# A change to a kernel

A Trainium2 kernel in raw Bass. Each change is traced through the code before it is run; then its result is given, and at the end why.

## The inputs

From the reference program:

~~~python
kernel_name = 'mk_decoder_postln_d2_seqx_r4_54d250'
~~~

The reference program's inputs, by name, type and shape:

~~~text
x: float32 [4, 1024, 256]
ctx_768: float32 [4, 77, 192]
L0_attn_w_attn: float32 [256, 768]
L0_attn_b_attn: float32 [768]
L0_attn_la_attn: float32 [256, 16]
L0_attn_lb_attn: float32 [16, 768]
L0_attn_w_proj: float32 [256, 256]
L0_attn_b_proj: float32 [256]
L0_attn_la_proj: float32 [256, 16]
L0_attn_lb_proj: float32 [16, 256]
L0_attn_kv_scale: float32 []
L0_attn_kv_zero_point: float32 []
L0_xattn_Wq: float32 [256, 256]
L0_xattn_bq: float32 [256]
L0_xattn_Wk: float32 [192, 256]
L0_xattn_bk: float32 [256]
L0_xattn_Wv: float32 [192, 256]
L0_xattn_bv: float32 [256]
L0_xattn_Wo: float32 [256, 256]
L0_xattn_bo: float32 [256]
L0_ffn_w1: float32 [1024, 256]
L0_ffn_conv_w: float32 [1024, 1, 3]
L0_ffn_conv_b: float32 [1024]
L0_ffn_w2: float32 [256, 1024]
L1_attn_A: float32 [64]
L1_attn_B_w: float32 [64, 256]
L1_attn_B_b: float32 [64]
L1_attn_C_w: float32 [256, 64]
L1_attn_C_b: float32 [256]
L1_attn_D_w: float32 [256, 256]
L1_attn_D_b: float32 [256]
L1_xattn_Wq: float32 [256, 1024]
L1_xattn_Wk: float32 [192, 1024]
L1_xattn_Wv: float32 [192, 1024]
L1_xattn_Wo: float32 [1024, 256]
L1_xattn_bo: float32 [256]
L1_ffn_ln1_g: float32 [256]
L1_ffn_ln1_b: float32 [256]
L1_ffn_w1: float32 [1024, 256]
L1_ffn_b1: float32 [1024]
L1_ffn_ln2_g: float32 [1024]
L1_ffn_ln2_b: float32 [1024]
L1_ffn_w2: float32 [256, 1024]
L1_ffn_b2: float32 [256]
~~~

## The kernel

This version passes the check below. Parts that the changes do not touch are left out, as marked.

~~~python
from contextlib import ExitStack
import numpy as np
import concourse.bass as bass
from concourse import mybir
from concourse.alu_op_type import AluOpType as ALU
F32 = mybir.dt.float32
BF16 = mybir.dt.bfloat16
ACT = mybir.ActivationFunctionType
AX = mybir.AxisListType
B, S, D = 4, 1024, 256
P = 128
NT = B * S // P
NC = S // P
KD = D // P
H0, DH0 = 16, 16
NCTX, DC = 77, 192
HID = 1024
KH = HID // P
STATE = 64
RANK = 16
LORA_SCALE = 2.0
SC = H0 * NCTX
VR, VN = 112, SC // 112
BANK = 512
MAGIC = 1.5 * 2.0 ** 23
# ... lines 26 to 30 left out
class Stage:
    def __init__(self, nc, name):
        self.nc, self.name, self.held = nc, name, []
    def sems(self, names):
        got = [self.nc.alloc_semaphore(f"{self.name}_{n}") for n in names.split()]
        self.held += got
        return got
    def slots(self, name, n):
        return self.sems(" ".join(f"{name}{u}" for u in range(n)))
    def end(self):
        self.nc.all_engine_barrier()
        self.nc.clear_and_free_semaphores(self.held)
        self.nc.all_engine_barrier()
def decoder(nc, A, out):
    V, G, C, T, SP = nc.vector, nc.gpsimd, nc.scalar, nc.tensor, nc.sync
    top = ExitStack()
    def sb(ctx, name, shape, dt=F32):
        return ctx.enter_context(nc.sbuf_tensor(name, shape, dt))
    def ring(ctx, name, n, shape, dt=F32):
        return [sb(ctx, f"{name}{u}", shape, dt) for u in range(n)]
    PS = top.enter_context(nc.psum_tensor("PS", [P, 8 * BANK], F32))
    def bank(i, n=1):
        return PS[:, i * BANK:(i + n) * BANK]
    X = sb(top, "X", [P, NT, D])
    ident = sb(top, "ident", [P, P])
    identb = sb(top, "identb", [P, P], BF16)
    ones = sb(top, "ones", [P, P])
# ... lines 58 to 63 left out
    def row(name):
        return A[name].partition_broadcast(P)
# ... lines 66 to 70 left out
    class Norm:
        def __init__(self, st, ctx, name, width, n=4):
            self.n, self.k, self.w = n, -(-width // BANK), min(BANK, width)
            self.six = ring(ctx, f"{name}_six", n, [P, 2, 6])
            self.mv, self.ve = ring(ctx, f"{name}_mv", n, [P, 2]), ring(ctx, f"{name}_ve", n, [P, 1])
            self.rs = ring(ctx, f"{name}_rs", n, [P, 1])
            self.stats_done, self.aggr_done, self.ve_done, self.rstd_done = st.sems(
                f"{name}_stats {name}_aggr {name}_ve {name}_rstd")
# ... lines 79 to 96 left out
    class Quant:
        def __init__(self, st, ctx, name, n=4):
            self.n = n
            self.amax, self.qs = ring(ctx, f"{name}_amax", n, [P, 1]), ring(ctx, f"{name}_qs", n, [P, 1])
            self.max_done, self.level_done, self.inv_done, self.scaled_done = st.sems(
                f"{name}_max {name}_level {name}_inv {name}_scaled")
# ... lines 103 to 118 left out
    st = Stage(nc, "init")
# ... lines 120 to 123 left out
        G.affine_select(out=ident[:, :], in_=ident[:, :], compare_op=ALU.not_equal, fill=1.0,
                        base=0, pattern=[[-1, P]], channel_multiplier=1).then_inc(i_ident, 1)
# ... lines 126 to 144 left out
    def project_qkv():
        ctx, st = ExitStack(), Stage(nc, "qkv")
# ... lines 147 to 163 left out
        def sp():
# ... lines 165 to 287 left out
        def pool():
            for m in range(NB):
                n = 2 * m
                for h in range(KD):
                    G.wait_ge(q32_done, n + h + 1)
                    G.tensor_scalar(QS[:, h, 0, block(m)], q32[(n + h) % 4][:, :], 1.0, 0.0, ALU.mult, ALU.add).then_inc(hi_done, 1)
                for h in range(KD):
                    G.wait_ge(r1_done, n + h + 1)
                    G.tensor_scalar(QS[:, h, 1, block(m)], r1[(n + h) % 4][:, :], 1.0, 0.0, ALU.mult, ALU.add).then_inc(mid_done, 1)
                for g in range(2):
                    G.wait_ge(v_int, n + g + 1)
                    G.tensor_scalar(VS[:, m * 4 + 2 * g:m * 4 + 2 * g + 2, :, 0:DH0],
                                    vt[(n + g) % 4][:, :].rearrange("p (t h d) -> p t h d", t=2, d=DH0),
                                    zp[:, :], kvs[:, 0:1], ALU.subtract, ALU.mult).then_inc(v_out, 1)
# ... lines 302 to 308 left out
    def self_attention():
        ctx, st = ExitStack(), Stage(nc, "attn")
        R, QUADS, PAIRS, BEHIND = 7, NT // 2, NT, 14
# ... lines 312 to 319 left out
        m_zero, m_made, ones_set = st.sems("m_zero m_made ones_set")
# ... lines 321 to 323 left out
        ROWS = [(0, 0, 1, 0), (1, 0, 2, 1), (2, 0, 3, 2), (3, 0, 4, 3), (4, 0, 4, 4), (4, 4, 1, 8),
# ... lines 325 to 341 left out
        def sp():
            def load(i):
                b, half, r0 = heads(i)
# ... lines 345 to 348 left out
                for e in range(2):
                    for j in range(3):
                        rows, of = slice(64 * e + 16 * j, 64 * e + 16 * j + 16), slice(r0 + 16 * e, r0 + 16 * e + 16)
# ... lines 352 to 365 left out
        def pe():
# ... lines 367 to 369 left out
            def maxima(c):
# ... lines 371 to 377 left out
                if i < PAIRS:
                    if n == 0:
                        T.wait_ge(pair_in[i % R], 16 * 12 * (i // R + 1))
                    qt, k0, w, _ = ROWS[n]
                    for e in range(2):
                        u, rows = row_unit(c, e), slice(64 * e, 64 * e + 48)
# ... lines 384 to 386 left out
            def by_key(n, pr):
# ... lines 388 to 391 left out
                u0, cols = key_unit(q, k, pr, 0), [0]
# ... lines 393 to 395 left out
                for at, (kt, q0, w) in zip(cols, KEYS[k]):
                    for e in range(2):
                        if at == 0 and u0 + e >= 3:
                            T.wait_ge(e_done, u0 + e - 2)
                        rows = slice(64 * e, 64 * e + 51)
# ... lines 401 to 409 left out
            def weighted(n, half):
# ... lines 411 to 418 left out
                for kt, q0, w in KEYS[k]:
                    lo, hi = max(at, 2 * half), min(at + w, 2 * half + 2)
                    if lo < hi:
                        first = q0 + lo - at
# ... lines 423 to 457 left out
        def dve():
# ... lines 459 to 484 left out
            def outputs(q, half):
# ... lines 486 to 490 left out
                rows = X[:, :, :].rearrange("p (c b) d -> p b c d", b=B)[:, b, 4 * half:4 * half + 4, 64 * g:64 * g + 64]
# ... lines 492 to 529 left out
        def pool():
# ... lines 531 to 540 left out
            def negated(i):
# ... lines 542 to 553 left out
                G.tensor_tensor(n_[:, :, :], r_[:, :, :], out_[:, :, 1, :], ALU.subtract).then_inc(neg, 1)
                G.wait_ge(neg, 6 * i + 5)
                G.tensor_scalar(out_[:, :, 2, :], n_[:, :, :], 1.0, 0.0, ALU.mult, ALU.add).then_inc(neg, 1)
# ... lines 557 to 560 left out
        sp()
        pe()
        act()
        dve()
# ... lines 565 to 570 stand in the diff
            self.narrow = layer == 0
# ... lines 572 to 576 left out
            self.ctx = ph = ExitStack()
# ... lines 578 to 587 left out
        def prepare(self, act_more):
            self.act_more = act_more
            pre = ExitStack()
            self.ctxT = sb(pre, self.L + "ctxT", [P, 2, B * NCTX])
            self.kT = sb(pre, self.L + "kT", [P, self.nblk, B * NCTX])
            if not self.narrow:
                self.wo = sb(pre, self.L + "wo", [P, self.nblk, D])
            self.keys()
            self.values()
            pre.close()
# ... lines 598 to 603 left out
        def keys(self):
            L, nblk, hb, wdt, dh, narrow = self.L, self.nblk, self.hb, self.wdt, self.dh, self.narrow
            inner, hm, bcol, ctxT, kT = self.inner, self.hm, self.bcol, self.ctxT, self.kT
            st, pre = Stage(nc, L + "keys"), ExitStack()
            ctx_s, wk = sb(pre, L + "ctx", [NCTX, B, DC]), sb(pre, L + "wk", [P, 2, inner])
# ... lines 609 to 614 left out
            ctx_in, w_in, k_in = st.sems("ctx_in w_in k_in")
            zeroed, hm_step, turned, ctxT_done, proj, proj_done = st.sems("zeroed hm turned ctxT proj proj_done")
            wq_tr, wqT0, wqT1, kx_done, m_mm, m_copy0, m_copy1 = st.sems("wq_tr wqT0 wqT1 kx m_mm m_copy0 m_copy1")
            loads = 5 if narrow else 2
            def sp():
                SP.dma_start(ctx_s[:, :, :], A["ctx_768"].rearrange("b k c -> k b c")).then_inc(ctx_in, 16)
                for k, n in cw:
                    SP.dma_start(wk[0:n, k, :], A[L + "Wk"][k * P:k * P + n, :]).then_inc(k_in, 16)
                if narrow:
                    with nc.allow_non_contiguous_dma("three bias vectors"):
                        for i, n in enumerate(("bq", "bk", "bv")):
                            SP.dma_start(bcol[:, i, :], A[L + n].rearrange("(k p) -> p k", p=P)).then_inc(k_in, 16)
                SP.dma_start(wq[:, :, :], A[L + "Wq"].rearrange("(k p) n -> p k n", p=P)).then_inc(w_in, 16)
                SP.dma_start(self.wo[:, :, :], A[L + "Wo"].rearrange("(k p) n -> p k n", p=P)).then_inc(w_in, 16)
                SP.dma_start(self.bo[:, :], row(L + "bo")).then_inc(w_in, 16)
                SP.wait_ge(w_in, 48)
            def pool():
                G.memset(hm[:, :], 1.0).then_inc(hm_step, 1)
                G.wait_ge(hm_step, 1)
                G.affine_select(out=hm[:, :], in_=hm[:, :], compare_op=ALU.is_ge, fill=0.0, base=0,
                                pattern=[[-dh, hb]], channel_multiplier=1).then_inc(hm_step, 1)
                G.wait_ge(hm_step, 2)
                G.affine_select(out=hm[:, :], in_=hm[:, :], compare_op=ALU.is_ge, fill=0.0,
                                base=dh - 1, pattern=[[dh, hb]], channel_multiplier=-1).then_inc(hm_step, 1)
# ... lines 639 to 702 left out
            def act():
                for k, n in cw:
                    C.wait_ge(turned, 1)
                    C.copy(ctxT[0:n, k, :], bank(k)[0:n, 0:B * NCTX]).then_inc(ctxT_done, 1)
                self.act_more(110)
# ... lines 708 to 714 left out
        def values(self):
            L, nblk, wdt, narrow, inner, meets, ctxT, kT, wo = (
                self.L, self.nblk, self.wdt, self.narrow, self.inner, self.meets, self.ctxT, self.kT, self.wo)
            st, pre = Stage(nc, L + "values"), ExitStack()
# ... lines 719 to 727 left out
            def sp():
                for k, n in cw:
                    SP.dma_start(wv[0:n, k, :], A[L + "Wv"][k * P:k * P + n, :]).then_inc(v_in, 16)
# ... lines 731 to 759 left out
            def collect(copy, b, h):
                mine = halves[h][0]
                first, n, w_ = (mine[0][0], len(mine), P) if narrow else (6 * h, min(6, VN - 6 * h), D)
# ... lines 763 to 786 left out
            def act():
                if narrow:
                    for b in range(B):
                        C.wait_ge(v_mm, 2 * b + 2)
                        collect(C.copy, b, 1).then_inc(v_copy1, 1)
                self.act_more(110)
            sp()
            pe()
            dve()
# ... lines 796 to 802 stand in the diff
        wdt, nblk, bo, bcol = x.wdt, x.nblk, x.bo, x.bcol
        cx, oT = ring(ctx, "cx", 2, [P, D]), ring(ctx, "c_oT", 2, [P, D])
        xT, qT, aT = ring(ctx, "d_xT", 2, [P, D]), ring(ctx, "d_qT", 2, [P, D]), ring(ctx, "d_aT", 2, [P, D])
# ... lines 806 to 810 left out
        c_tr, c_oT, c_mm, c_xb, c_y, c_xn = st.sems("c_tr c_oT c_mm c_xb c_y c_xn")
        d_tr, d_xT, d_q, d_qT, d_xb, d_sc, d_clip, d_mx, d_sub, d_exp, d_den, d_rden, d_p, d_ptr, d_pT = st.sems(
            "d_tr d_xT d_q d_qT d_xb d_sc d_clip d_mx d_sub d_exp d_den d_rden d_p d_ptr d_pT")
        d_o, d_aT, d_mm, d_y, d_xn = st.sems("d_o d_aT d_mm d_y d_xn")
# ... lines 815 to 820 stand in the diff
            return a[:, :].unsqueeze(2).broadcast_to([P, H0, NCTX])
# ... lines 822 to 828 stand in the diff
        def pe():
            tb = bank(3)[:, D:2 * D].bitcast(BF16)
            for j in range(LAST + 1):
                e, c, sc, f, o, p = j - 9, j - 1, j - 4, j - 3, j - 6, j - 5
                if on(e):
                    T.wait_ge(e_xq, e + 1)
                    T.wait_ge(d_qT, min(f, NT))
                    if e >= 1:
                        T.wait_ge(e_rsb, e)
                    transposes(eq[e % 2], tb, KD).then_inc(e_tr, 1)
                    T.wait_ge(e_ds, e + 1)
                    T.matmul(bank(3)[:, 0:P], dsc[e % 2][:, :], ident[:, :], start=True, stop=True).then_inc(e_bc, 1)
                if on(c):
# ... lines 842 to 845 left out
                    transposes(X[:, c, :], bank(7), KD).then_inc(c_tr, 1)
                if on(sc):
                    T.wait_ge(d_qT, sc + 1)
                    if sc >= 1:
                        T.wait_ge(d_clip, sc)
                    for c0 in range(0, SC, BANK):
                        end = min(c0 + BANK, SC)
                        for q in range(nblk):
                            a, z = max(c0, q * wdt), min(end, (q + 1) * wdt)
                            if a < z:
# ... lines 856 to 866 stand in the diff
                        T.wait_ge(d_qT, f)
                    if e >= 0:
                        T.wait_ge(e_rsb, e + 1)
                    transposes(X[:, f, :], bank(3), KD).then_inc(d_tr, 1)
# ... lines 871 to 894 left out
                if on(p):
                    T.wait_ge(d_p, p + 1)
                    if p >= 1:
                        T.wait_ge(d_pT, p)
                    for i in range(VN):
                        last = T.transpose(PS[0:VR, 4 * BANK + i * P:4 * BANK + (i + 1) * P], s[p % 4][:, i * VR:(i + 1) * VR], ident[:, :])
                    last.then_inc(d_ptr, 1)
        def dve():
            V.memset(XQ[:, :, :, 0:W:W - 1], 0.0)
            V.memset(RS[:, :, 0:W:W - 1], 0.0)
            for j in range(LAST + 1):
                p, sc, c, q, o = j - 5, j - 4, j - 1, j - 8, j - 6
                if on(p):
                    V.wait_ge(d_exp, p + 1)
                    V.tensor_reduce(den[p % 4][:, :], by_head(s[p % 4][:, :]), AX.X, ALU.add).then_inc(d_den, 1)
                    V.wait_ge(d_den, p + 1)
                    V.reciprocal(den[p % 4][:, :], den[p % 4][:, :]).then_inc(d_rden, 1)
# ... lines 912 to 935 left out
                if on(q):
                    qE.dve_inverse(q)
                    qE.dve_scale(q, et[q % 2][:, :], X[:, q, :])
# ... lines 939 to 943 left out
                if on(o):
# ... lines 945 to 947 left out
                    V.wait_ge(d_y, o + 1)
# ... lines 949 to 954 stand in the diff
                e, c, sc, f, o, p = j - 9, j - 1, j - 4, j - 3, j - 6, j - 5
                if on(e):
                    at = (e // B) * P + 1
                    C.wait_ge(e_bc, e + 1)
                    C.copy(XQ[:, :, e % B, at:at + P], tb[:, 0:D].rearrange("p (k n) -> p k n", k=KD)).then_inc(e_xqT, 1)
                    C.copy(RS[:, e % B, at:at + P], bank(3)[:, 0:P]).then_inc(e_rsb, 1)
# ... lines 961 to 966 stand in the diff
                if on(o):
                    C.wait_ge(d_o, o + 1)
                    C.copy(aT[o % 2][:, :], bank(7)[:, 0:D]).then_inc(d_aT, 1)
                if on(f):
# ... lines 971 to 973 left out
                    for q in range(nblk):
                        last = C.activation(qT[f % 2][:, q * P:(q + 1) * P], bank(3)[:, q * P:(q + 1) * P], ACT.Identity,
                                            bias=bcol[:, 0, q:q + 1], scale=1.0)
                    last.then_inc(d_qT, 1)
                if on(sc):
                    C.wait_ge(d_sub, sc + 1)
                    C.activation(s[sc % 4][:, :], s[sc % 4][:, :], ACT.Exp).then_inc(d_exp, 1)
                if on(p):
                    C.wait_ge(d_ptr, p + 1)
                    if p >= 2:
                        C.wait_ge(d_o, p - 1)
                    C.copy(pT[p % 2][:, :], PS[0:VR, 4 * BANK:4 * BANK + VN * P]).then_inc(d_pT, 1)
        def pool():
            for j in range(LAST + 1):
                p, c, a, f, o = j - 5, j - 1, j, j - 3, j - 6
                if on(p):
                    G.wait_ge(d_rden, p + 1)
                    G.tensor_tensor(by_head(s[p % 4][:, :]), by_head(s[p % 4][:, :]), over_keys(den[p % 4]), ALU.mult).then_inc(d_p, 1)
                if on(a):
                    G.wait_ge(x_in[a % 2], landed(a, 2))
                    G.tensor_tensor(cx[a % 2][:, :], cx[a % 2][:, :], bp[:, :], ALU.add).then_inc(c_xb, 1)
                if on(c):
                    nC.pool_rstd(c)
                if on(f):
                    G.wait_ge(c_xn, f + 1)
                    if f >= 4:
                        G.wait_ge(d_xn, f - 3)
# ... lines 1001 to 1006 stand in the diff
        act()
# ... lines 1008 to 1123 stand in the diff
        tmp, hq, hqT = ring(ctx, "f_tmp", 2, [P, HID]), ring(ctx, "f_hq", 2, [P, HID], BF16), ring(ctx, "f_hqT", 2, [P, HID], BF16)
        y, xT, ds = ring(ctx, "f_y", 2, [P, D]), ring(ctx, "f_xT", 2, [P, D]), ring(ctx, "f_ds", 4, [P, 1])
        conv_in, conv_ready, f_mm, f_h, f_cm, f_cC, f_cL, f_cR, f_silu = st.sems(
            "conv_in conv_ready mm h cm cC cL cR silu")
        f_gtr, f_hq, f_ds, f_hqtr, f_hqT, f_mm2, f_y, f_xn, f_xtr, f_xT, f_bmm = st.sems(
            "gtr hq ds hqtr hqT mm2 y xn xtr xT bmm")
        qF, nF = Quant(st, ctx, "qF"), Norm(st, ctx, "nF", D)
        def on(i):
            return 0 <= i < NT
        def sp():
            with nc.allow_non_contiguous_dma("convolution weights"):
                SP.dma_start(cw[:, :, :], A["L0_ffn_conv_w"].rearrange("(j p) a k -> p j (a k)", p=P)).then_inc(conv_in, 16)
                SP.dma_start(cb[:, :], A["L0_ffn_conv_b"].rearrange("(j p) -> p j", p=P)).then_inc(conv_in, 16)
        def rows(i):
# ... lines 1138 to 1242 left out
        def act():
            for j in range(NT + 3):
                b = j - 1
                if j >= 7:
                    R.act_states(11)
                if on(b):
                    C.wait_ge(f_cR, b + 1)
                    C.activation(g[b % 2][:, :, :], g[b % 2][:, :, :], ACT.Silu).then_inc(f_silu, 1)
                if j >= 7:
                    R.act_states(11)
        def pool():
            for j in range(NT + 3):
                b, d = j - 1, j - 3
                if on(b):
                    if b == 0:
                        G.wait_ge(conv_ready, 1)
                    G.wait_ge(f_h, b + 1)
                    if b >= 2:
                        G.wait_ge(f_cL, b - 1)
                    G.tensor_tensor(c0[b % 2][:, :, :], h[b % 2][:, :, 1:P + 1], cw[:, :, 1:2].broadcast_to([P, KH, P]), ALU.mult).then_inc(f_cm, 1)
                    G.wait_ge(f_cm, b + 1)
                    G.tensor_tensor(c0[b % 2][:, :, :], c0[b % 2][:, :, :], cb[:, :].unsqueeze(2).broadcast_to([P, KH, P]), ALU.add).then_inc(f_cC, 1)
                if on(d):
                    nF.pool_rstd(d)
        sp()
        pe()
        dve()
        act()
# ... lines 1271 to 1277 stand in the diff
        bo = x.bo
        ib, iT = ring(ctx, "i_xb", 2, [P, D]), ring(ctx, "i_xT", 2, [P, D])
# ... lines 1280 to 1282 left out
        i_tr, i_xT, i_mm, i_xb, i_y, i_xn = st.sems("i_tr i_xT i_mm i_xb i_y i_xn")
        d_tr, d_xT, d_xb, d_sc, d_mx, d_sub, d_exp, d_den, d_rden, d_p, d_ptr, d_pT, d_mm, d_y, d_xn = st.sems(
# ... lines 1285 to 1296 stand in the diff
                if on(c):
                    if c >= 6:
                        T.wait_ge(d_y, c - 5)
                    elif c >= 1:
                        T.wait_ge(i_y, c)
                    transposes(X[:, c, :], bank(7), KD).then_inc(i_tr, 1)
                if on(sc):
                    T.wait_ge(d_xT, sc + 1)
                    if sc >= 1:
                        T.wait_ge(d_sub, sc)
                    for c0 in range(0, SC, BANK):
                        end = min(c0 + BANK, SC)
                        for k in range(KD):
                            last = T.matmul(PS[:, c0:end], xT[sc % 2][:, k * P:(k + 1) * P], x.M[:, k, sc % B, c0:end],
                                            start=k == 0, stop=k == KD - 1)
                    last.then_inc(d_sc, 1)
                if on(c):
                    T.wait_ge(i_xT, c + 1)
                    rows = slice(64 * (c % 2), 64 * (c % 2) + 64)
                    for k in range(KD):
                        T.matmul(bank(7)[:, 0:D], iT[c % 2][:, k * P:(k + 1) * P], R.DwT[:, k, :], start=k == 0, stop=False)
# ... lines 1318 to 1323 stand in the diff
                        T.wait_ge(d_xT, f)
                    transposes(X[:, f, :], bank(3), KD).then_inc(d_tr, 1)
                if on(o):
# ... lines 1327 to 1330 left out
                        T.wait_ge(d_y, o)
                    for i in range(VN):
# ... lines 1333 to 1338 stand in the diff
                        T.wait_ge(d_pT, p)
                    for i in range(VN):
                        last = T.transpose(PS[0:VR, 4 * BANK + i * P:4 * BANK + (i + 1) * P], s[p % 4][:, i * VR:(i + 1) * VR], ident[:, :])
                    last.then_inc(d_ptr, 1)
        def dve():
            for j in range(LAST + 1):
                p, sc, c, o = j - 5, j - 4, j - 1, j - 6
                if on(p):
                    V.wait_ge(d_exp, p + 1)
                    V.tensor_reduce(den[p % 4][:, :], by_head(s[p % 4][:, :]), AX.X, ALU.add).then_inc(d_den, 1)
                    V.wait_ge(d_den, p + 1)
                    V.reciprocal(den[p % 4][:, :], den[p % 4][:, :]).then_inc(d_rden, 1)
# ... lines 1351 to 1361 left out
                if on(c):
# ... lines 1363 to 1365 left out
                    nI.dve_apply(c, X[:, c, :], ib[c % 2][:, :]).then_inc(i_xn, 1)
                if on(o):
# ... lines 1368 to 1370 left out
                    V.wait_ge(d_y, o + 1)
# ... lines 1372 to 1377 stand in the diff
                R.act_states(6)
                if on(c):
                    C.wait_ge(i_tr, c + 1)
                    C.copy(iT[c % 2][:, :], bank(7)[:, 0:D]).then_inc(i_xT, 1)
                if on(f):
# ... lines 1383 to 1385 left out
                    C.copy(xT[f % 2][:, :], bank(3)[:, 0:D]).then_inc(d_xT, 1)
                R.act_states(6)
# ... lines 1388 to 1393 stand in the diff
                        C.wait_ge(d_mm, p - 1)
                    C.copy(pT[p % 2][:, :], PS[0:VR, 4 * BANK:4 * BANK + VN * P]).then_inc(d_pT, 1)
        def pool():
            for j in range(LAST + 1):
                p, c, a, f, o = j - 5, j - 1, j, j - 3, j - 6
                if on(p):
                    G.wait_ge(d_rden, p + 1)
                    G.tensor_tensor(by_head(s[p % 4][:, :]), by_head(s[p % 4][:, :]), over_keys(den[p % 4]), ALU.mult).then_inc(d_p, 1)
                if on(c):
                    nI.pool_rstd(c)
                if on(a):
                    if a >= 2:
                        G.wait_ge(i_xn, a - 1)
                    G.tensor_tensor(ib[a % 2][:, :], X[:, a, :], R.cd[:, :], ALU.add).then_inc(i_xb, 1)
                if on(f):
                    G.wait_ge(i_xn, f + 1)
                    if f >= 4:
                        G.wait_ge(d_xn, f - 3)
# ... lines 1412 to 1417 stand in the diff
        pool()
# ... lines 1419 to 1430 stand in the diff
        up, down = sb(ctx, "j_up", [P, 1]), sb(ctx, "j_down", [P, 1])
# ... lines 1432 to 1434 left out
        h, hn = ring(ctx, "j_h", 3, [P, HID]), ring(ctx, "j_hn", 3, [P, HID])
        t2, hqT = ring(ctx, "j_t2", 2, [P, HID]), ring(ctx, "j_hqT", 2, [P, HID], BF16)
        y, xn = ring(ctx, "j_y", 2, [P, D]), ring(ctx, "j_xn", 4, [P, D])
        vec_in, consts, j_ln, j_lg, j_lb, j_xb, j_ds, j_tr, j_xqT, j_mm, j_h, j_gelu = st.sems(
            "vec_in consts ln lg lb xb ds tr xqT mm h gelu")
        j_l2g, j_l2b, j_t2, j_ds2, j_hqtr, j_hqT, j_mm2, n_y, n_xn = st.sems(
# ... lines 1441 to 1446 left out
        def sp():
            for d, n in ((g1_, "ln1_g"), (b1_, "ln1_b"), (g2_, "ln2_g"), (b2_, "ln2_b"), (bh, "b1"), (bo, "b2")):
                SP.dma_start(d[:, :], row("L1_ffn_" + n)).then_inc(vec_in, 16)
            for i in range(NT):
                SP.wait_ge(n_xn, i + 1)
                SP.dma_start(out_rows[tokens(i), :], xn[i % 4][:, :]).then_inc(out_st[i % 4], 16)
            for u in range(4):
                SP.wait_ge(out_st[u], 16 * (NT // 4))
# ... lines 1455 to 1566 left out
        def pool():
            G.wait_ge(vec_in, 96)
            for j in range(NT + 6):
# ... lines 1570 to 1582 left out
                if on(a):
                    G.wait_ge(j_lg, a + 1)
                    G.tensor_tensor(l1[a % 4][:, :], l1[a % 4][:, :], b1_[:, :], ALU.add).then_inc(j_lb, 1)
        sp()
# ... lines 1587 to 1590 left out
        st.end()
        ctx.close()
    project_qkv()
    self_attention()
    qkv.close()
# ... lines 1596 to 1607 stand in the diff
          "L0_attn_b_proj", "L0_attn_la_proj", "L0_attn_lb_proj", "L0_attn_kv_scale", "L0_attn_kv_zero_point",
          "L0_xattn_Wq", "L0_xattn_bq", "L0_xattn_Wk", "L0_xattn_bk", "L0_xattn_Wv", "L0_xattn_bv", "L0_xattn_Wo",
          "L0_xattn_bo", "L0_ffn_w1", "L0_ffn_conv_w", "L0_ffn_conv_b", "L0_ffn_w2", "L1_attn_A", "L1_attn_B_w",
          "L1_attn_B_b", "L1_attn_C_w", "L1_attn_C_b", "L1_attn_D_w", "L1_attn_D_b", "L1_xattn_Wq", "L1_xattn_Wk",
          "L1_xattn_Wv", "L1_xattn_Wo", "L1_xattn_bo", "L1_ffn_ln1_g", "L1_ffn_ln1_b", "L1_ffn_w1", "L1_ffn_b1",
          "L1_ffn_ln2_g", "L1_ffn_ln2_b", "L1_ffn_w2", "L1_ffn_b2"]
# ... lines 1614 to 1628 left out
~~~

## The check

Each version is built for the chip and then run in the instruction-level simulator with its race detector on. The run must end, and the outputs must be finite and agree with the reference within bounds. A version can fail by a data race, a semaphore race, a deadlock, NaN or inf, wrong values, a read of memory that it has not written, or a refusal by the build. The simulator fills memory that was never written with NaN and refuses most reads of bytes that still belong to an earlier tile. The race detector takes semaphore waits and drains, with what follows from them, as order. Queue order serves between TensorE's matmuls and transposes, except in the row-tile case below; on another engine it does not order a compute instruction's write after an earlier compute instruction's read, whatever the distance. It also counts as data races, when nothing orders them, two engines on one PSUM bank and 32-partition quadrant, reads included; two matmuls from different row tiles of one tiling mode into one bank and quadrant; and two Pool instructions in which different Q7 cores both read or both write the same 16 partitions, the cores being counted from each operand's start partition. A wait on an engine's compute instruction covers its earlier compute instructions. Most reads of SBUF or PSUM bytes last written under another tensor's name are refused, padding included.

## Change 1, to the kernel above

~~~diff
--- before.py
+++ after.py
@@ -565,6 +565,140 @@
         pool()
         st.end()
         ctx.close()
+    class Ternary:
+        def __init__(self, ctx, name, dram, rows, cols):
+            self.name, self.dram, self.rows, self.cols = name, dram, rows, cols
+            self.wT = sb(ctx, name, [P, cols // P, rows], BF16)
+            self.scale = sb(ctx, name + "_scale", [P, 1])
+        def host(self, st, ctx, first, raw, rounded, behind=None):
+            self.first, self.raw, self.wb, self.behind = first, raw, rounded, behind
+            self.part, self.sum, self.inv = (sb(ctx, f"{self.name}_{x}", [P, 1]) for x in ("part", "sum", "inv"))
+            n = self.name
+            self.w_in, self.summed, self.scaled, self.inv_done, self.low, self.high, self.wb_done, self.turned, self.copied = st.sems(
+                f"{n}_in {n}_summed {n}_scaled {n}_inv {n}_low {n}_high {n}_wb {n}_turned {n}_copied")
+        def half(self, store, u):
+            flat = store[:, :].rearrange("p (h n) -> p h n", h=2)
+            return flat[:, u, :]
+        def sp(self):
+            if self.behind:
+                SP.wait_ge(self.behind.wb_done, 2)
+            SP.dma_start(self.raw[:, :].rearrange("p (k n) -> p k n", n=self.cols),
+                         self.dram.rearrange("(k p) n -> p k n", p=P)).then_inc(self.w_in, 16)
+        def dve(self, s):
+            k = s - self.first
+            if k == 0:
+                V.wait_ge(self.w_in, 16)
+                V.tensor_reduce(self.part[:, :], self.raw[:, :], AX.X, ALU.add, apply_absolute_value=True).then_inc(self.summed, 1)
+            if k == 2:
+                V.wait_ge(self.copied, 1)
+                V.tensor_scalar(self.scale[:, :], self.sum[:, :], 1.0 / (self.rows * self.cols), 1e-5, ALU.mult, ALU.max).then_inc(self.scaled, 1)
+                V.wait_ge(self.scaled, 1)
+                V.reciprocal(self.inv[:, :], self.scale[:, :]).then_inc(self.inv_done, 1)
+        def pool(self, s):
+            k = s - self.first - 3
+            if k in (0, 1):
+                G.wait_ge(self.inv_done, 1)
+                G.tensor_scalar(self.half(self.raw, k), self.half(self.raw, k), self.inv[:, :], 1.0, ALU.mult, ALU.min).then_inc(self.high, 1)
+            if k in (2, 3):
+                G.wait_ge(self.high, k - 1)
+                G.tensor_scalar(self.half(self.raw, k - 2), self.half(self.raw, k - 2), -1.0, MAGIC, ALU.max, ALU.add).then_inc(self.low, 1)
+            if k in (4, 5):
+                G.wait_ge(self.low, k - 3)
+                if self.behind:
+                    G.wait_ge(self.behind.turned, 5)
+                G.tensor_scalar(self.half(self.wb, k - 4), self.half(self.raw, k - 4), MAGIC, None, ALU.subtract).then_inc(self.wb_done, 1)
+        def pe(self, s):
+            k = s - self.first
+            if k == 1:
+                T.wait_ge(self.summed, 1)
+                T.matmul(bank(3)[:, 0:1], ones[:, :], self.part[:, :], start=True, stop=True).then_inc(self.turned, 1)
+            if 10 <= k < 14:
+                T.wait_ge(self.wb_done, 2)
+                tb, kr = bank(3)[:, 0:D].bitcast(BF16), self.rows // P
+                for i in range(4):
+                    c, r = divmod(4 * (k - 10) + i, kr)
+                    last = T.transpose(tb[:, i * P:(i + 1) * P], self.wb[:, r * self.cols + c * P:r * self.cols + (c + 1) * P], identb[:, :])
+                last.then_inc(self.turned, 1)
+        def pe_free(self, s):
+            k = s - self.first
+            if k == 1:
+                T.wait_ge(self.copied, 1)
+            if 10 <= k < 14:
+                T.wait_ge(self.copied, k - 8)
+        def act(self, s):
+            k = s - self.first
+            if k == 1:
+                C.wait_ge(self.turned, 1)
+                C.copy(self.sum[:, :], bank(3)[:, 0:1]).then_inc(self.copied, 1)
+            if 10 <= k < 14:
+                C.wait_ge(self.turned, k - 8)
+                C.copy(self.wT[:, :, :].rearrange("p a b -> p (a b)")[:, (k - 10) * BANK:(k - 9) * BANK],
+                       bank(3)[:, 0:D].bitcast(BF16)).then_inc(self.copied, 1)
+    class Recurrence:
+        def __init__(self, ctx):
+            self.BU = self.ST = sb(ctx, "ST", [P, 2, S])
+            self.aexp, self.bb = sb(ctx, "aexp", [P, 1]), sb(ctx, "bb", [P, 1])
+            self.BwT, self.CwT = sb(ctx, "BwT", [P, KD, STATE]), sb(ctx, "CwT", [P, D])
+            self.DwT, self.cd = sb(ctx, "DwT", [P, KD, D]), sb(ctx, "cd", [P, D])
+            self.zero = sb(ctx, "zero", [P, 1])
+            self.st, self.t = Stage(nc, "rec"), 0
+            self.fed, self.step = self.st.sems("fed step")
+        def act_states(self, n):
+            for t in range(self.t, min(S, self.t + n)):
+                if t % P == 0:
+                    C.wait_ge(self.fed, B * (t // P) + B)
+                for m in range(2):
+                    if t:
+                        C.wait_ge(self.step, 2 * t - 1 + m)
+                    C.activation(self.ST[:, m, t:t + 1], self.ST[:, m, t - 1:t] if t else self.zero[:, :], ACT.Tanh,
+                                 bias=self.BU[:, m, t:t + 1], scale=self.aexp[:, :]).then_inc(self.step, 1)
+            self.t = min(S, self.t + n)
+        def host(self, st, ctx, first):
+            self.first = first
+            self.bw, self.cwt = sb(ctx, "bw", [STATE, D]), sb(ctx, "cwt", [P, KD, 2, STATE])
+            self.dw, self.db = sb(ctx, "dw", [P, KD, D]), sb(ctx, "db", [P, D])
+            self.w_in, self.turned, self.copied = st.sems("rec_in rec_turned rec_copied")
+        def sp(self):
+            for h in range(2):
+                rows = slice(64 * h, 64 * h + 64)
+                SP.dma_start(self.aexp[rows, :], A["L1_attn_A"].rearrange("(n a) -> n a", a=1)).then_inc(self.w_in, 16)
+                SP.dma_start(self.bb[rows, :], A["L1_attn_B_b"].rearrange("(n a) -> n a", a=1)).then_inc(self.w_in, 16)
+                SP.dma_start(self.cwt[:, :, h, :], A["L1_attn_C_w"].rearrange("(k p) n -> p k n", p=P)).then_inc(self.w_in, 16)
+            SP.dma_start(self.bw[:, :], A["L1_attn_B_w"]).then_inc(self.w_in, 16)
+            SP.dma_start(self.dw[:, :, :], A["L1_attn_D_w"].rearrange("(k p) n -> p k n", p=P)).then_inc(self.w_in, 16)
+            SP.dma_start(self.cd[:, :], row("L1_attn_C_b")).then_inc(self.w_in, 16)
+            SP.dma_start(self.db[:, :], row("L1_attn_D_b")).then_inc(self.w_in, 16)
+        def dve(self, s):
+            if s == self.first:
+                V.memset(self.zero[:, :], 0.0)
+                V.wait_ge(self.w_in, 160)
+                V.tensor_add(self.cd[:, :], self.cd[:, :], self.db[:, :])
+        def pe(self, s):
+            k, to = s - self.first, bank(3)[:, 0:D]
+            if 0 <= k < 4:
+                T.wait_ge(self.w_in, 160)
+                for i in range(KD):
+                    if k == 0:
+                        last = T.transpose(to[:, i * STATE:(i + 1) * STATE], self.bw[:, i * P:(i + 1) * P], ident[0:STATE, 0:STATE])
+                    elif k == 1:
+                        last = T.transpose(to[:, i * P:(i + 1) * P], self.cwt[:, i, :, :].rearrange("p a n -> p (a n)"), ident[:, :])
+                    else:
+                        last = T.transpose(to[:, i * P:(i + 1) * P], self.dw[:, i, (k - 2) * P:(k - 1) * P], ident[:, :])
+                last.then_inc(self.turned, 1)
+        def pe_free(self, s):
+            if 0 <= s - self.first < 4:
+                T.wait_ge(self.copied, s - self.first + 1)
+        def act(self, s):
+            k, of = s - self.first, bank(3)[:, 0:D]
+            if 0 <= k < 4:
+                C.wait_ge(self.turned, k + 1)
+                if k == 0:
+                    C.activation(self.aexp[:, :], self.aexp[:, :], ACT.Exp)
+                    C.copy(self.BwT[:, :, :], of[:, 0:P].rearrange("p (k n) -> p k n", k=KD)).then_inc(self.copied, 1)
+                elif k == 1:
+                    C.copy(self.CwT[:, :], of).then_inc(self.copied, 1)
+                else:
+                    C.copy(self.DwT[:, k - 2, :], of).then_inc(self.copied, 1)
     class Cross:
         def __init__(self, layer):
             self.L = f"L{layer}_xattn_"
@@ -796,7 +930,7 @@
             act()
             st.end()
             pre.close()
-    def cross_layer0(XQ, RS):
+    def cross_layer0(XQ, RS, w1, w2, R):
         x = Cross(0)
         x.prepare(lambda n: None)
         ctx, st = x.ctx, Stage(nc, "cross0")
@@ -815,6 +949,10 @@
         e_xq, e_ds, e_tr, e_bc, e_xqT, e_rsb, e_zero = st.sems("e_xq e_ds e_tr e_bc e_xqT e_rsb e_zero")
         nC, nD, qE = Norm(st, ctx, "nC", D), Norm(st, ctx, "nD", D), Quant(st, ctx, "qE")
         LAST = NT + 9
+        raw, rounded = sb(ctx, "f_raw", [P, KH * D]), sb(ctx, "f_rounded", [P, KH * D], BF16)
+        w1.host(st, ctx, 2, raw, rounded)
+        w2.host(st, ctx, 17, raw, rounded, w1)
+        R.host(st, ctx, 32)
         def by_head(a):
             return a.rearrange("p (h k) -> p h k", h=H0)
         def over_keys(a):
@@ -822,7 +960,11 @@
         def on(i):
             return 0 <= i < NT
         def sp():
+            w1.sp()
+            R.sp()
             for i in range(NT):
+                if i == 16:
+                    w2.sp()
                 if i >= 2:
                     SP.wait_ge(c_xn, i - 1)
                 SP.dma_start(cx[i % 2][:, :], x_rows[tokens(i), :]).then_inc(x_in[i % 2], 16)
@@ -856,11 +998,21 @@
                                 last = T.matmul(PS[:, a:z], qT[sc % 2][:, q * P:(q + 1) * P],
                                                 x.KX[:, q, sc % B, a - q * wdt:z - q * wdt], start=True, stop=True)
                     last.then_inc(d_sc, 1)
+                if e >= 0:
+                    T.wait_ge(e_rsb, min(e + 1, NT))
+                if f >= 1:
+                    T.wait_ge(d_qT, min(f, NT))
+                w1.pe(j)
+                w2.pe(j)
+                R.pe(j)
                 if on(c):
                     T.wait_ge(c_oT, c + 1)
                     for k in range(KD):
                         last = T.matmul(bank(7)[:, 0:D], oT[c % 2][:, k * P:(k + 1) * P], wp[:, k, :], start=k == 0, stop=k == KD - 1)
                     last.then_inc(c_mm, 1)
+                w1.pe_free(j)
+                w2.pe_free(j)
+                R.pe_free(j)
                 if on(f):
                     T.wait_ge(c_xn, f + 1)
                     if f >= 1:
@@ -949,6 +1101,9 @@
                     nD.dve_stats(o, xb[o % 4])
                     nD.dve_moments(o)
                     nD.dve_apply(o, X[:, o, :], xb[o % 4][:, :]).then_inc(d_xn, 1)
+                w1.dve(j)
+                w2.dve(j)
+                R.dve(j)
         def act():
             tb = bank(3)[:, D:2 * D].bitcast(BF16)
             for j in range(LAST + 1):
@@ -961,6 +1116,9 @@
                 if on(c):
                     C.wait_ge(c_tr, c + 1)
                     C.copy(oT[c % 2][:, :], bank(7)[:, 0:D]).then_inc(c_oT, 1)
+                w1.act(j)
+                w2.act(j)
+                R.act(j)
                 if on(f):
                     C.wait_ge(d_tr, f + 1)
                     C.copy(xT[f % 2][:, :], bank(3)[:, 0:D]).then_inc(d_xT, 1)
@@ -1001,6 +1159,8 @@
                     G.tensor_tensor(xb[f % 4][:, :], X[:, f, :], bo[:, :], ALU.add).then_inc(d_xb, 1)
                 if on(o):
                     nD.pool_rstd(o)
+                w1.pool(j)
+                w2.pool(j)
         sp()
         pe()
         dve()
@@ -1008,116 +1168,8 @@
         pool()
         st.end()
         ctx.close()
-    class Ternary:
-        def __init__(self, ctx, name, dram, rows, cols):
-            self.name, self.dram, self.rows, self.cols = name, dram, rows, cols
-            self.wT = sb(ctx, name, [P, cols // P, rows], BF16)
-            self.scale = sb(ctx, name + "_scale", [P, 1])
-        def prepare(self):
-            name, rows, cols, wT, scale = self.name, self.rows, self.cols, self.wT, self.scale
-            kr, kc = rows // P, cols // P
-            pre, st = ExitStack(), Stage(nc, name)
-            w, wb = sb(pre, name + "_w", [P, kr, cols]), sb(pre, name + "_wb", [P, kr, cols], BF16)
-            part, inv = sb(pre, name + "_part", [P, 1]), sb(pre, name + "_inv", [P, 1])
-            w_in, summed, total, step, rounded, turned, copied = st.sems("w_in summed total step rounded turned copied")
-            def sp():
-                SP.dma_start(w[:, :, :], self.dram.rearrange("(k p) n -> p k n", p=P)).then_inc(w_in, 16)
-            def dve():
-                V.wait_ge(w_in, 16)
-                V.tensor_reduce(part[:, :], w[:, :, :], AX.XY, ALU.add, apply_absolute_value=True).then_inc(summed, 1)
-                V.wait_ge(total, 1)
-                V.tensor_scalar(scale[:, :], bank(0)[:, 0:1], 1.0 / (rows * cols), 1e-5, ALU.mult, ALU.max).then_inc(step, 1)
-                V.wait_ge(step, 1)
-                V.reciprocal(inv[:, :], scale[:, :]).then_inc(step, 1)
-                V.wait_ge(step, 2)
-                V.tensor_scalar(w[:, :, :], w[:, :, :], inv[:, :], 1.0, ALU.mult, ALU.min).then_inc(step, 1)
-                V.wait_ge(step, 3)
-                V.tensor_scalar(w[:, :, :], w[:, :, :], -1.0, MAGIC, ALU.max, ALU.add).then_inc(step, 1)
-                V.wait_ge(step, 4)
-                V.tensor_scalar(wb[:, :, :], w[:, :, :], MAGIC, None, ALU.subtract).then_inc(rounded, 1)
-                for c in range(kc):
-                    V.wait_ge(turned, c + 1)
-                    V.tensor_copy(wT[:, c, :], bank(c % 8).bitcast(BF16)[:, 0:rows]).then_inc(copied, 1)
-            def pe():
-                T.wait_ge(summed, 1)
-                T.matmul(bank(0)[:, 0:1], ones[:, :], part[:, :], start=True, stop=True).then_inc(total, 1)
-                T.wait_ge(rounded, 1)
-                for c in range(kc):
-                    tb = bank(c % 8).bitcast(BF16)
-                    for r in range(kr):
-                        last = T.transpose(tb[:, r * P:(r + 1) * P], wb[:, r, c * P:(c + 1) * P], identb[:, :])
-                    last.then_inc(turned, 1)
-            sp()
-            dve()
-            pe()
-            st.end()
-            pre.close()
-    class Recurrence:
-        def __init__(self, ctx):
-            self.ST, self.BU = sb(ctx, "ST", [P, 2, S]), sb(ctx, "BU", [P, 2, S])
-            self.aexp, self.bb = sb(ctx, "aexp", [P, 1]), sb(ctx, "bb", [P, 1])
-            self.BwT, self.CwT = sb(ctx, "BwT", [P, KD, STATE]), sb(ctx, "CwT", [P, D])
-            self.DwT, self.cd = sb(ctx, "DwT", [P, KD, D]), sb(ctx, "cd", [P, D])
-            self.zero = sb(ctx, "zero", [P, 1])
-            self.st, self.t = Stage(nc, "rec"), 0
-            self.fed, self.step = self.st.sems("fed step")
-        def act_states(self, n):
-            for t in range(self.t, min(S, self.t + n)):
-                if t % P == 0:
-                    C.wait_ge(self.fed, B * (t // P) + B)
-                for m in range(2):
-                    if t:
-                        C.wait_ge(self.step, 2 * t - 1 + m)
-                    C.activation(self.ST[:, m, t:t + 1], self.ST[:, m, t - 1:t] if t else self.zero[:, :], ACT.Tanh,
-                                 bias=self.BU[:, m, t:t + 1], scale=self.aexp[:, :]).then_inc(self.step, 1)
-            self.t = min(S, self.t + n)
-        def prepare(self):
-            pre, st = ExitStack(), Stage(nc, "recpre")
-            bw, cwt = sb(pre, "bw", [STATE, D]), sb(pre, "cwt", [P, KD, 2, STATE])
-            dw, db = sb(pre, "dw", [P, KD, D]), sb(pre, "db", [P, D])
-            in_, turned = st.sems("in turned")
-            def sp():
-                for h in range(2):
-                    rows = slice(64 * h, 64 * h + 64)
-                    SP.dma_start(self.aexp[rows, :], A["L1_attn_A"].rearrange("(n a) -> n a", a=1)).then_inc(in_, 16)
-                    SP.dma_start(self.bb[rows, :], A["L1_attn_B_b"].rearrange("(n a) -> n a", a=1)).then_inc(in_, 16)
-                    SP.dma_start(cwt[:, :, h, :], A["L1_attn_C_w"].rearrange("(k p) n -> p k n", p=P)).then_inc(in_, 16)
-                SP.dma_start(bw[:, :], A["L1_attn_B_w"]).then_inc(in_, 16)
-                SP.dma_start(dw[:, :, :], A["L1_attn_D_w"].rearrange("(k p) n -> p k n", p=P)).then_inc(in_, 16)
-                SP.dma_start(self.cd[:, :], row("L1_attn_C_b")).then_inc(in_, 16)
-                SP.dma_start(db[:, :], row("L1_attn_D_b")).then_inc(in_, 16)
-            def pe():
-                T.wait_ge(in_, 160)
-                for k in range(KD):
-                    T.transpose(bank(k)[:, 0:STATE], bw[:, k * P:(k + 1) * P], ident[0:STATE, 0:STATE])
-                    T.transpose(bank(k)[:, P:2 * P], cwt[:, k, :, :].rearrange("p a n -> p (a n)"), ident[:, :])
-                    for j in range(KD):
-                        last = T.transpose(bank(k)[:, (2 + j) * P:(3 + j) * P], dw[:, j, k * P:(k + 1) * P], ident[:, :])
-                    last.then_inc(turned, 1)
-            def act():
-                C.wait_ge(in_, 160)
-                C.activation(self.aexp[:, :], self.aexp[:, :], ACT.Exp)
-            def dve():
-                V.memset(self.zero[:, :], 0.0)
-                V.wait_ge(in_, 160)
-                V.tensor_add(self.cd[:, :], self.cd[:, :], db[:, :])
-                for k in range(KD):
-                    V.wait_ge(turned, k + 1)
-                    V.tensor_copy(self.BwT[:, k, :], bank(k)[:, 0:STATE])
-                    V.tensor_copy(self.CwT[:, k * P:(k + 1) * P], bank(k)[:, P:2 * P])
-                    V.tensor_copy(self.DwT[:, k, :], bank(k)[:, 2 * P:4 * P])
-            sp()
-            pe()
-            act()
-            dve()
-            st.end()
-            pre.close()
-    def ffn0_and_recurrence(R, XQ, RS):
-        ctx = ExitStack()
-        w1, w2 = Ternary(ctx, "f_w1T", A["L0_ffn_w1"], HID, D), Ternary(ctx, "f_w2T", A["L0_ffn_w2"], D, HID)
-        w1.prepare()
-        w2.prepare()
-        st = Stage(nc, "ffn0")
+    def ffn0_and_recurrence(R, XQ, RS, w1, w2):
+        ctx, st = ExitStack(), Stage(nc, "ffn0")
         cw, cb = sb(ctx, "f_cw", [P, KH, 3]), sb(ctx, "f_cb", [P, KH])
         HW = P + 2
         h, c0, g = ring(ctx, "f_h", 2, [P, KH, HW]), ring(ctx, "f_c0", 2, [P, KH, P]), ring(ctx, "f_g", 2, [P, KH, P])
@@ -1271,7 +1323,7 @@
         pool()
         st.end()
         ctx.close()
-    def cross_layer1(R):
+    def cross_layer1(R, w1, w2):
         x = Cross(1)
         x.prepare(R.act_states)
         ctx, st = x.ctx, Stage(nc, "cross1")
@@ -1285,12 +1337,18 @@
             "d_tr d_xT d_xb d_sc d_mx d_sub d_exp d_den d_rden d_p d_ptr d_pT d_mm d_y d_xn")
         nI, nD = Norm(st, ctx, "nI", D), Norm(st, ctx, "nE", D)
         LAST = NT + 6
+        raw, rounded = sb(ctx, "j_raw", [P, KH * D]), sb(ctx, "j_rounded", [P, KH * D], BF16)
+        w1.host(st, ctx, 2, raw, rounded)
+        w2.host(st, ctx, 17, raw, rounded, w1)
         def by_head(a):
             return a.rearrange("p (h k) -> p h k", h=H0)
         def over_keys(a):
             return a[:, :].unsqueeze(2).broadcast_to([P, H0, NCTX])
         def on(i):
             return 0 <= i < NT
+        def sp():
+            w1.sp()
+            w2.sp()
         def pe():
             for j in range(LAST + 1):
                 c, sc, f, o, p = j - 1, j - 4, j - 3, j - 6, j - 5
@@ -1318,6 +1376,8 @@
                     T.wait_ge(R.step, 2 * P * (c // B + 1))
                     T.matmul(bank(7)[:, 0:D], R.ST[rows, (c % B) // 2, (c // B) * P:(c // B) * P + P], R.CwT[rows, :],
                              start=False, stop=True).then_inc(i_mm, 1)
+                w1.pe_free(j - 1)
+                w2.pe_free(j - 1)
                 if on(f):
                     T.wait_ge(i_xn, f + 1)
                     if f >= 1:
@@ -1333,6 +1393,10 @@
                         last = T.matmul(bank(7)[:, 0:D], pT[o % 2][:, i * P:(i + 1) * P], x.VW[:, i, o % B, :],
                                         start=i == 0, stop=i == VN - 1)
                     last.then_inc(d_mm, 1)
+                if f >= 0:
+                    T.wait_ge(d_xT, min(f + 1, NT))
+                w1.pe(j)
+                w2.pe(j)
                 if on(p):
                     T.wait_ge(d_p, p + 1)
                     if p >= 1:
@@ -1372,6 +1436,8 @@
                     nD.dve_stats(o, xb[o % 4])
                     nD.dve_moments(o)
                     nD.dve_apply(o, X[:, o, :], xb[o % 4][:, :]).then_inc(d_xn, 1)
+                w1.dve(j)
+                w2.dve(j)
         def act():
             for j in range(LAST + 1):
                 c, sc, f, p = j - 1, j - 4, j - 3, j - 5
@@ -1388,6 +1454,8 @@
                 if on(sc):
                     C.wait_ge(d_sub, sc + 1)
                     C.activation(s[sc % 4][:, :], s[sc % 4][:, :], ACT.Exp).then_inc(d_exp, 1)
+                w1.act(j)
+                w2.act(j)
                 if on(p):
                     C.wait_ge(d_ptr, p + 1)
                     if p >= 2:
@@ -1412,6 +1480,9 @@
                     G.tensor_tensor(xb[f % 4][:, :], X[:, f, :], bo[:, :], ALU.add).then_inc(d_xb, 1)
                 if on(o):
                     nD.pool_rstd(o)
+                w1.pool(j)
+                w2.pool(j)
+        sp()
         pe()
         dve()
         act()
@@ -1419,12 +1490,8 @@
         st.end()
         R.st.end()
         ctx.close()
-    def ffn1():
-        ctx = ExitStack()
-        w1, w2 = Ternary(ctx, "j_w1T", A["L1_ffn_w1"], HID, D), Ternary(ctx, "j_w2T", A["L1_ffn_w2"], D, HID)
-        w1.prepare()
-        w2.prepare()
-        st = Stage(nc, "ffn1")
+    def ffn1(w1, w2):
+        ctx, st = ExitStack(), Stage(nc, "ffn1")
         g1_, b1_ = sb(ctx, "j_g1", [P, D]), sb(ctx, "j_b1", [P, D])
         g2_, b2_ = sb(ctx, "j_g2", [P, HID]), sb(ctx, "j_b2", [P, HID])
         bh, bo = sb(ctx, "j_bh", [P, HID]), sb(ctx, "j_bo", [P, D])
@@ -1596,12 +1663,15 @@
     R = Recurrence(mid)
     quant = ExitStack()
     XQ, RS = sb(quant, "XQ", [P, KD, B, W], BF16), sb(quant, "RS", [P, B, W])
-    cross_layer0(XQ, RS)
-    R.prepare()
-    ffn0_and_recurrence(R, XQ, RS)
+    f1, f2 = Ternary(quant, "f_w1T", A["L0_ffn_w1"], HID, D), Ternary(quant, "f_w2T", A["L0_ffn_w2"], D, HID)
+    cross_layer0(XQ, RS, f1, f2, R)
+    ffn0_and_recurrence(R, XQ, RS, f1, f2)
     quant.close()
-    cross_layer1(R)
-    ffn1()
+    late = ExitStack()
+    j1, j2 = Ternary(late, "j_w1T", A["L1_ffn_w1"], HID, D), Ternary(late, "j_w2T", A["L1_ffn_w2"], D, HID)
+    cross_layer1(R, j1, j2)
+    ffn1(j1, j2)
+    late.close()
     mid.close()
     top.close()
 INPUTS = ["x", "ctx_768", "L0_attn_w_attn", "L0_attn_b_attn", "L0_attn_la_attn", "L0_attn_lb_attn", "L0_attn_w_proj",
~~~

### Trace

1. Hunks in order.
 - `Ternary` gains `host`, `sp`, `dve`, `pool`, `pe`, `pe_free` and `act`. They use SBUF raw/rounded/part/sum/inv, nine semaphores each, and bank 3.
 - `Recurrence` sets `self.BU = self.ST` and has its setup split the same way, also in bank 3.
 - `cross_layer0` gets the hosts at 2, 17 and 32, loads in `sp`, two bank-3 waits, and calls in all engine loops.
 - The old `prepare` blocks go; `ffn0_and_recurrence` takes w1, w2.
 - `cross_layer1` gets the hosts at 2 and 17, a new `sp`, and calls with `pe_free(j - 1)`.
 - `ffn1` takes its weights; the driver allocates f1, f2 in `quant` and j1, j2 in `late`.

2. Shapes. w1 has rows 1024, cols 256: wT is [P,2,1024], kr = 8. At k=10, `divmod(0..3, 8)` gives c=0, r=0..3; at k=13, indices 12..15 give c=1, r=4..7. The flat position c*1024+r*128 equals index*128, so `(k - 10) * BANK` is the right 512-element chunk. For w2, kr = 2 and c*256+r*128 again equals index*128. The source `r * self.cols + c * P` tops out at 7*256+256 = 2048 for w1 and 1024+1024 = 2048 for w2, the width of `rounded`. Bank 3 columns 0:256 in fp32 hold 512 bf16 values, four transposes in contiguous even runs.

3. Ternary chain for w1 in cross0. j=2: DVE waits `w_in` 16 and increments `summed`. j=3: PE waits `summed` 1, `turned` becomes 1; ACT waits 1, `copied` becomes 1. j=4: DVE waits `copied` 1, then `scaled`, then `inv_done`. Pool j=5,6 scales the halves; j=7 and 8 wait `high` 1 and 2; j=9 and 10 wait `low` 1 and 2, and `wb_done` reaches 2. PE j=12 waits 2; `turned` becomes 2, and ACT waits k-8 = 2. At j=15 the value is 5 on both sides. Each in-place Pool rewrite has its own wait on the earlier pass, and all Pool operands start at partition 0, so the Q7 cores keep their own partitions.

4. Reuse of raw and rounded by w2. Could the second load overwrite raw early? `SP.wait_ge(self.behind.wb_done, 2)` follows Pool's last read of raw; the DVE reduction precedes that through `summed`, `turned`, `copied`, `inv_done`. Could Pool overwrite `rounded` while w1 is still being transposed? `G.wait_ge(self.behind.turned, 5)` is the matmul plus all four transpose batches. In cross0 `w2.sp()` is issued before the load of i=16, and j=17 is its first consumer. SP has by then waited only on `c_xn` up to 14, which is reached about j=15. No cycle.

5. Bank 3 in cross0. Scores span 1232 columns, banks 0 to 2; P transposes span 1408 columns, banks 4 to 6; bank 7 is separate. Bank 3 holds the e transposes and broadcast, then the hosted work, then the f transposes and projection. Can hosted PE writes meet an ACT read? `T.wait_ge(e_rsb, min(e + 1, NT))` covers the RS copy and, being later on ACT, the XQ copy. `T.wait_ge(d_qT, min(f, NT))` covers the previous projection read. At j=3, f=0 and e=-6: no user of bank 3 precedes in this stage. At j=35, f=32 and min gives 32. Afterwards `pe_free` waits for `copied` before the f block, or before the next e block. Every printed reader of bank 3 is ACT. The projection lines 871 to 894 are left out.

6. Does that placement deadlock? PE at iteration j waits `e_rsb` e+1; ACT makes it at the head of j, after `e_bc`, which PE issued earlier in j. Between `w1.pe` and `pe_free` PE waits `c_oT`, which ACT makes before `w1.act`. ACT then waits `turned`, already issued. DVE and Pool host work stands at the ends of their iterations and depends on earlier iterations only (summed j-1, inv_done j-1, wb_done at least two back). All waits close.

7. Recurrence setup, j=32 to 35. Loads: six in the loop plus four, 160. PE waits 160; k=0 writes two 64-column transposes and ACT copies 0:128 as [2,64]. k=1 fills 256 columns for CwT. k=2,3 put `dw[:, i, (k-2)*P:...]` into `DwT[:, k-2, i*P:]`, the deleted mapping. The Exp on `aexp` lacks its own wait on `w_in`, yet `turned` 1 follows PE's wait for it. DVE does the memset and the add after 160. All later readers are past `st.end()`. Two K=64 transposes share one row tile, so no row-tile clash.

8. BU aliasing ST. Does a state write destroy an input still needed? The activation for t reads `ST[:, m, t-1:t]` and bias `BU[:, m, t:t + 1]` and writes column t. The bias of t is used by this instruction only, and column t-1 was finished under the `step` wait. Feeding must cover a whole 128-token block before ACT starts it: `fed` at `B * (t // P) + B`. The feeder lines are left out; the wait implies their columns belong to blocks not yet started. Nothing printed reads BU after its state.

9. cross1. PE order: `pe_free(j - 1)`, f transposes, o, wait `d_xT` min(f+1, NT), `w1.pe(j)`. At j=3 PE waits `d_xT` 1; ACT makes it before its `w1.act(3)`. At j=4 PE waits `copied` 1 before writing f=1. At j=12..15 each next iteration waits 2..5; w2's last batch at j=30 is freed at 31. ACT's exp stands before `w1.act` and waits `d_sub`, fed by PE scores earlier in j; its p copy waits `d_ptr`, which PE issues after `w1.pe` without needing `copied`. No cycle.

10. Space, worst among the changed stages in cross0, bytes per partition. X and constants 34048; Recurrence 12896; XQ and RS 2*16416 with W=1026; f1, f2 8256; KX 19712; narrow VB, taken as 12 blocks of 4*128 fp32, 24576; s 19712; pT 11264; five pairs of [P,D] 10240; xb 4096; wq, wo, wp 6144; bo, bp 2048. That is 185824. The smaller e, den, norm and quant rings add about 5900; raw and rounded 12288; part, sum and inv 192; Recurrence host 5120. About 209300 against the Trainium skill's ≈208 KiB. Several sizes are inferred because their lines are left out, so this margin of some 3.5 KiB is the weakest point. cross1 comes to less, and `late`'s 8 KiB there equals the dropped BU.

11. New operands. GpSimd touches only SBUF; the sum goes from bank 3 through ACT to SBUF before DVE uses it. The min, max, add and subtract arithmetic is unchanged, with fp32 stored between passes, so the MAGIC rounding still holds. New semaphores, about 21 per stage, stay under the 256 on the core, of which some are reserved. The closing order late, mid, top is nested.

12. Forecast. No ordering fault was found. The riskiest new access is the hosted PE write to bank 3, closed by the `e_rsb` and `d_qT` waits before it and by `pe_free` after it. The residual risk is the SBUF total in cross0. The forecast is a pass.

Verdict before the run: it passes the check (chance of passing: 80 in 100).

### Result

The version passed the check. It also gave the right result on a Trainium2 chip.

## Why change 1 passed

A near version failed with a data race:

~~~text
PsumBankConflict: PSUM bank conflict (core 0): PE WRITE(PS) and the earlier DVE READ(PS) both use PSUM bank 7, partitions 0-31, and nothing orders them: the earlier instruction is DVE instruction #1596 and engine PE is only synchronized with DVE instructions through #1595.
Prior Instruction I-13046 : DVE TensorTensor wait:S[cross0_c_xb]>=3 out=[dt.float32@cx0_set:[[256, 128], [1, 256]]] in=[dt.float32@PS_set+3584:[[4096, 128], [1, 256]], dt.float32@cx0_set:[[256, 128], [1, 256]]] op=AluOpType.add  update:S[cross0_c_y]++1
[cut]
~~~

From that version to this one (the hunks that bear on the fault; 11 others are left out):

~~~diff
--- before.py
+++ after.py
@@ -573,8 +573,8 @@
         def host(self, st, ctx, first, raw, rounded, behind=None):
             self.first, self.raw, self.wb, self.behind = first, raw, rounded, behind
-            self.part, self.inv = sb(ctx, self.name + "_part", [P, 1]), sb(ctx, self.name + "_inv", [P, 1])
+            self.part, self.sum, self.inv = (sb(ctx, f"{self.name}_{x}", [P, 1]) for x in ("part", "sum", "inv"))
             n = self.name
-            self.w_in, self.summed, self.total, self.scaled, self.inv_done, self.low, self.high, self.wb_done, self.turned, self.copied = st.sems(
-                f"{n}_in {n}_summed {n}_total {n}_scaled {n}_inv {n}_low {n}_high {n}_wb {n}_turned {n}_copied")
+            self.w_in, self.summed, self.scaled, self.inv_done, self.low, self.high, self.wb_done, self.turned, self.copied = st.sems(
+                f"{n}_in {n}_summed {n}_scaled {n}_inv {n}_low {n}_high {n}_wb {n}_turned {n}_copied")
         def half(self, store, u):
             flat = store[:, :].rearrange("p (h n) -> p h n", h=2)
@@ -591,6 +591,6 @@
                 V.tensor_reduce(self.part[:, :], self.raw[:, :], AX.X, ALU.add, apply_absolute_value=True).then_inc(self.summed, 1)
             if k == 2:
-                V.wait_ge(self.total, 1)
-                V.tensor_scalar(self.scale[:, :], bank(7)[:, D:D + 1], 1.0 / (self.rows * self.cols), 1e-5, ALU.mult, ALU.max).then_inc(self.scaled, 1)
+                V.wait_ge(self.copied, 1)
+                V.tensor_scalar(self.scale[:, :], self.sum[:, :], 1.0 / (self.rows * self.cols), 1e-5, ALU.mult, ALU.max).then_inc(self.scaled, 1)
                 V.wait_ge(self.scaled, 1)
                 V.reciprocal(self.inv[:, :], self.scale[:, :]).then_inc(self.inv_done, 1)
@@ -612,24 +612,27 @@
             if k == 1:
                 T.wait_ge(self.summed, 1)
-                if self.behind:
-                    T.wait_ge(self.behind.copied, 4)
-                T.matmul(bank(7)[:, D:D + 1], ones[:, :], self.part[:, :], start=True, stop=True).then_inc(self.total, 1)
+                T.matmul(bank(3)[:, 0:1], ones[:, :], self.part[:, :], start=True, stop=True).then_inc(self.turned, 1)
             if 10 <= k < 14:
                 T.wait_ge(self.wb_done, 2)
-                if k == 10:
-                    T.wait_ge(self.scaled, 1)
-                else:
-                    T.wait_ge(self.copied, k - 10)
-                tb, kr = bank(7)[:, D:2 * D].bitcast(BF16), self.rows // P
+                tb, kr = bank(3)[:, 0:D].bitcast(BF16), self.rows // P
                 for i in range(4):
                     c, r = divmod(4 * (k - 10) + i, kr)
                     last = T.transpose(tb[:, i * P:(i + 1) * P], self.wb[:, r * self.cols + c * P:r * self.cols + (c + 1) * P], identb[:, :])
                 last.then_inc(self.turned, 1)
+        def pe_free(self, s):
+            k = s - self.first
+            if k == 1:
+                T.wait_ge(self.copied, 1)
+            if 10 <= k < 14:
+                T.wait_ge(self.copied, k - 8)
         def act(self, s):
-            k = s - self.first - 10
-            if 0 <= k < 4:
-                C.wait_ge(self.turned, k + 1)
-                C.copy(self.wT[:, :, :].rearrange("p a b -> p (a b)")[:, k * BANK:(k + 1) * BANK],
-                       bank(7)[:, D:2 * D].bitcast(BF16)).then_inc(self.copied, 1)
+            k = s - self.first
+            if k == 1:
+                C.wait_ge(self.turned, 1)
+                C.copy(self.sum[:, :], bank(3)[:, 0:1]).then_inc(self.copied, 1)
+            if 10 <= k < 14:
+                C.wait_ge(self.turned, k - 8)
+                C.copy(self.wT[:, :, :].rearrange("p a b -> p (a b)")[:, (k - 10) * BANK:(k - 9) * BANK],
+                       bank(3)[:, 0:D].bitcast(BF16)).then_inc(self.copied, 1)
     class Recurrence:
         def __init__(self, ctx):
@@ -997,4 +999,11 @@
                                                 x.KX[:, q, sc % B, a - q * wdt:z - q * wdt], start=True, stop=True)
                     last.then_inc(d_sc, 1)
+                if e >= 0:
+                    T.wait_ge(e_rsb, min(e + 1, NT))
+                if f >= 1:
+                    T.wait_ge(d_qT, min(f, NT))
+                w1.pe(j)
+                w2.pe(j)
+                R.pe(j)
                 if on(c):
                     T.wait_ge(c_oT, c + 1)
@@ -1002,4 +1011,7 @@
                         last = T.matmul(bank(7)[:, 0:D], oT[c % 2][:, k * P:(k + 1) * P], wp[:, k, :], start=k == 0, stop=k == KD - 1)
                     last.then_inc(c_mm, 1)
+                w1.pe_free(j)
+                w2.pe_free(j)
+                R.pe_free(j)
                 if on(f):
                     T.wait_ge(c_xn, f + 1)
@@ -1040,7 +1052,4 @@
                         last = T.transpose(PS[0:VR, 4 * BANK + i * P:4 * BANK + (i + 1) * P], s[p % 4][:, i * VR:(i + 1) * VR], ident[:, :])
                     last.then_inc(d_ptr, 1)
-                w1.pe(j)
-                w2.pe(j)
-                R.pe(j)
         def dve():
             V.memset(XQ[:, :, :, 0:W:W - 1], 0.0)
@@ -1108,4 +1117,7 @@
                     C.wait_ge(c_tr, c + 1)
                     C.copy(oT[c % 2][:, :], bank(7)[:, 0:D]).then_inc(c_oT, 1)
+                w1.act(j)
+                w2.act(j)
+                R.act(j)
                 if on(f):
                     C.wait_ge(d_tr, f + 1)
~~~

The riskiest access is the hosted TensorE write, which must find a PSUM bank that no other engine is reading. The Trainium skill's PSUM page gives the rule: two engines collide on one bank and 32-partition quadrant, even at disjoint columns.

The near version wrote `bank(7)[:, D:D + 1]` at the end of PE's iteration. Its message names a DVE add that reads bank 7 columns 0 to 255, waits for `cross0_c_xb` 3 and increments `cross0_c_y`. That is tile c=2, at j=3. The PE write is cut from the message; it is likely w1's k=1 matmul, whose `T.wait_ge(self.summed, 1)` covers only DVE work up to the j=2 reduction. Different columns did not help.

The passing version writes `bank(3)[:, 0:1]`, and ACT copies it to `self.sum`, so DVE no longer reads PSUM for the scale. In cross0, ACT is the only printed reader of bank 3. `T.wait_ge(e_rsb, min(e + 1, NT))` and `T.wait_ge(d_qT, min(f, NT))` order its earlier reads before the hosted write. `pe_free` waits for `copied` before PE writes the bank again. ACT makes `c_oT` before `w1.act(j)`, so PE's wait on it between those calls closes no cycle.

The trace in hindsight. The forecast was right. Step 5 decided it, and step 6 closed the deadlock question. Step 11 is false in "about 21 per stage": cross0 gains 9 + 9 + 3 = 21, but cross1 gains only 9 + 9 = 18; its conclusion stands. Step 7's "the memset and the add after 160" misplaces the memset: `V.memset(self.zero[:, :], 0.0)` stands before `V.wait_ge(self.w_in, 160)`, which is harmless because no load writes `zero`.

Step 10 rested on left-out declarations: W, KX, VB, the weights and several rings were inferred. Its listed sum recomputes to 185824 and the total to 209324, a margin of about 3,500 bytes, but the pass shows only that the kernel fits, not that total. Step 8 left the feeder of `BU` unseen, and step 5 the projection; the pass settles both for this kernel, and the separate chip run gave the right result.

To carry over. When work is hosted inside a running pipeline and borrows PSUM, list every engine that reads the chosen bank, at any column, and check that the new write waits for each one's last read and that the next user waits for the new reader.
